# Start-up reordering of a two-stage pre-activation convolution kernel: split input semaphores, earlier weight scaling, statistics matmuls moved within the group loop

A Trainium2 kernel in raw Bass, reviewed for correctness before it was run.

## The reference

~~~python
import numpy as np
import jax
import jax.numpy as jnp
def _softmax(x, axis=-1):
    return jax.nn.softmax(x, axis=axis)
def _gelu(x):
    return jax.nn.gelu(x, approximate=True)
def _silu(x):
    return jax.nn.silu(x)
def _sigmoid(x):
    return jax.nn.sigmoid(x)
def _layernorm(x, axis=-1, eps=1e-05):
    m = jnp.mean(x, axis=axis, keepdims=True)
    v = jnp.var(x, axis=axis, keepdims=True)
    return (x - m) / jnp.sqrt(v + eps)
def _scatter_add(tgt, idx, src, axis=0):
    return tgt.at[idx].add(src)
def _segment_sum(src, seg, n):
    return jax.ops.segment_sum(src, seg, n)
kernel_name = 'mk_conv_preact_d2_conv_nchw256_r2_dc9fe8'
def setup_inputs(seed: int=0):
    np.random.seed(seed)
    _w = jnp.asarray
    def _rec_inputs():
        import jax
        import jax.numpy as jnp
        _gk = jax.random.key(seed)
        x = -0.000125 + 0.9999 * jax.random.normal(jax.random.fold_in(_gk, 1), (2, 128, 128, 128), jnp.float32)
        return x
    x = _rec_inputs()
    def _L0_conv_setup():
        import jax, jax.numpy as jnp
        import numpy as np
        B, N, D = (2, 128, 128)
        key = jax.random.key(seed)
        ks = jax.random.split(key, 9)
        s = 1.0 / np.sqrt(D)
        return {'pair_repr': jax.random.normal(ks[0], (B, N, N, D), dtype=jnp.float32), 'Wa': jax.random.uniform(ks[1], (D, D), jnp.float32, -s, s), 'ba': jax.random.uniform(ks[2], (D,), jnp.float32, -s, s), 'Wb': jax.random.uniform(ks[3], (D, D), jnp.float32, -s, s), 'bb': jax.random.uniform(ks[4], (D,), jnp.float32, -s, s), 'Wg': jax.random.uniform(ks[5], (D, D), jnp.float32, -s, s), 'bg': jax.random.uniform(ks[6], (D,), jnp.float32, -s, s), 'Wo': jax.random.uniform(ks[7], (D, D), jnp.float32, -s, s), 'bo': jax.random.uniform(ks[8], (D,), jnp.float32, -s, s)}
    _L0_conv_all = _L0_conv_setup()
    _L0_conv_in = {k: v for k, v in _L0_conv_all.items() if k in ('Wa', 'ba', 'Wb', 'bb', 'Wg', 'bg', 'Wo', 'bo')}
    del _L0_conv_all
    def _L1_conv_setup():
        import jax, jax.numpy as jnp
        import numpy as np
        B, C, O, H, W = (8, 128, 128, 32, 32)
        K = 3
        def _bilinear_gather(x, py, px):
            Bb, Cc, Hh, Ww = x.shape
            y0f = jnp.floor(py)
            x0f = jnp.floor(px)
            wy = (py - y0f).reshape(Bb, 1, -1)
            wx = (px - x0f).reshape(Bb, 1, -1)
            y0 = y0f.astype(jnp.int32)
            x0 = x0f.astype(jnp.int32)
            flat = x.reshape(Bb, Cc, Hh * Ww)
            def gather(yi, xi):
                valid = (yi >= 0) & (yi < Hh) & (xi >= 0) & (xi < Ww)
                yc = jnp.clip(yi, 0, Hh - 1)
                xc = jnp.clip(xi, 0, Ww - 1)
                idx = (yc * Ww + xc).reshape(Bb, 1, -1)
                g = jnp.take_along_axis(flat, jnp.broadcast_to(idx, (Bb, Cc, idx.shape[-1])), axis=2)
                return g * valid.reshape(Bb, 1, -1).astype(x.dtype)
            v00 = gather(y0, x0)
            v01 = gather(y0, x0 + 1)
            v10 = gather(y0 + 1, x0)
            v11 = gather(y0 + 1, x0 + 1)
            return v00 * (1 - wy) * (1 - wx) + v01 * (1 - wy) * wx + v10 * wy * (1 - wx) + v11 * wy * wx
        key = jax.random.key(seed)
        k1, k2, k3 = jax.random.split(key, 3)
        x = jax.random.normal(k1, (B, C, H, W), dtype=jnp.float32)
        w_off = jax.random.normal(k2, (2 * K * K, C, K, K), dtype=jnp.float32) * 0.01
        b_off = jnp.zeros((2 * K * K,), dtype=jnp.float32)
        bound = float(np.sqrt(6.0 / (C * K * K + O * K * K)))
        w_def = jax.random.uniform(k3, (O, C, K, K), dtype=jnp.float32, minval=-bound, maxval=bound)
        return {'x': x, 'w_off': w_off, 'b_off': b_off, 'w_def': w_def}
    _L1_conv_all = _L1_conv_setup()
    _L1_conv_in = {k: v for k, v in _L1_conv_all.items() if k in ('w_off', 'b_off', 'w_def')}
    del _L1_conv_all
    return {'x': x, 'L0_conv_Wa': _L0_conv_in['Wa'], 'L0_conv_ba': _L0_conv_in['ba'], 'L0_conv_Wb': _L0_conv_in['Wb'], 'L0_conv_bb': _L0_conv_in['bb'], 'L0_conv_Wg': _L0_conv_in['Wg'], 'L0_conv_bg': _L0_conv_in['bg'], 'L0_conv_Wo': _L0_conv_in['Wo'], 'L0_conv_bo': _L0_conv_in['bo'], 'L1_conv_w_off': _L1_conv_in['w_off'], 'L1_conv_b_off': _L1_conv_in['b_off'], 'L1_conv_w_def': _L1_conv_in['w_def']}
def reference(x, L0_conv_Wa, L0_conv_ba, L0_conv_Wb, L0_conv_bb, L0_conv_Wg, L0_conv_bg, L0_conv_Wo, L0_conv_bo, L1_conv_w_off, L1_conv_b_off, L1_conv_w_def):
    import jax
    import jax.numpy as jnp
    def _L0_conv_ref(pair_repr, Wa, ba, Wb, bb, Wg, bg, Wo, bo):
        import jax, jax.numpy as jnp
        import numpy as np
        B, N, D = (2, 128, 128)
        a = pair_repr @ Wa + ba
        b = pair_repr @ Wb + bb
        g = jax.nn.sigmoid(pair_repr @ Wg + bg)
        ab = jnp.einsum('bijk,bikl->bijl', a, b)
        return g * ab @ Wo + bo
    def _L1_conv_ref(x, w_off, b_off, w_def):
        import jax, jax.numpy as jnp
        import numpy as np
        B, C, O, H, W = (8, 128, 128, 32, 32)
        K = 3
        def _bilinear_gather(x, py, px):
            Bb, Cc, Hh, Ww = x.shape
            y0f = jnp.floor(py)
            x0f = jnp.floor(px)
            wy = (py - y0f).reshape(Bb, 1, -1)
            wx = (px - x0f).reshape(Bb, 1, -1)
            y0 = y0f.astype(jnp.int32)
            x0 = x0f.astype(jnp.int32)
            flat = x.reshape(Bb, Cc, Hh * Ww)
            def gather(yi, xi):
                valid = (yi >= 0) & (yi < Hh) & (xi >= 0) & (xi < Ww)
                yc = jnp.clip(yi, 0, Hh - 1)
                xc = jnp.clip(xi, 0, Ww - 1)
                idx = (yc * Ww + xc).reshape(Bb, 1, -1)
                g = jnp.take_along_axis(flat, jnp.broadcast_to(idx, (Bb, Cc, idx.shape[-1])), axis=2)
                return g * valid.reshape(Bb, 1, -1).astype(x.dtype)
            v00 = gather(y0, x0)
            v01 = gather(y0, x0 + 1)
            v10 = gather(y0 + 1, x0)
            v11 = gather(y0 + 1, x0 + 1)
            return v00 * (1 - wy) * (1 - wx) + v01 * (1 - wy) * wx + v10 * wy * (1 - wx) + v11 * wy * wx
        x = jax.nn.relu(x)
        offset = jax.lax.conv_general_dilated(x, w_off, (1, 1), ((1, 1), (1, 1)), dimension_numbers=('NCHW', 'OIHW', 'NCHW')) + b_off[None, :, None, None]
        Bb, Cc, Hh, Ww = x.shape
        Ho, Wo = (offset.shape[2], offset.shape[3])
        K2 = K * K
        off = offset.reshape(Bb, K2, 2, Ho, Wo)
        ky, kx = jnp.meshgrid(jnp.arange(K), jnp.arange(K), indexing='ij')
        ky = ky.reshape(-1).astype(x.dtype)
        kx = kx.reshape(-1).astype(x.dtype)
        base_y = jnp.arange(Ho, dtype=x.dtype)[None, :, None] - 1.0 + ky[:, None, None]
        base_x = jnp.arange(Wo, dtype=x.dtype)[None, None, :] - 1.0 + kx[:, None, None]
        py = base_y + off[:, :, 0]
        px = base_x + off[:, :, 1]
        samp = _bilinear_gather(x, py, px).reshape(Bb, Cc, K2, Ho, Wo)
        out = jnp.einsum('bckhw,ock->bohw', samp, w_def.reshape(w_def.shape[0], Cc, K2))
        return out
    def _gn(v, G=32, eps=1e-05):
        B_, C_, H_, W_ = v.shape
        g = v.reshape(B_, G, C_ // G, H_, W_)
        m = jnp.mean(g, axis=(2, 3, 4), keepdims=True)
        s = jnp.var(g, axis=(2, 3, 4), keepdims=True)
        return ((g - m) / jnp.sqrt(s + eps)).reshape(v.shape)
    def _ln_c(v, eps=1e-06):
        m = jnp.mean(v, axis=1, keepdims=True)
        s = jnp.var(v, axis=1, keepdims=True)
        return (v - m) / jnp.sqrt(s + eps)
    def _ln_t(v, eps=1e-05):
        m = jnp.mean(v, axis=-1, keepdims=True)
        s = jnp.var(v, axis=-1, keepdims=True)
        return (v - m) / jnp.sqrt(s + eps)
    def _to_tokens(v):
        B_, C_, H_, W_ = v.shape
        return v.reshape(B_, C_, H_ * W_).transpose(0, 2, 1)
    def _from_tokens(t, like):
        B_, C_, H_, W_ = like.shape
        return t.transpose(0, 2, 1).reshape(B_, C_, H_, W_)
    x = x + _L0_conv_ref(_gn(x), L0_conv_Wa, L0_conv_ba, L0_conv_Wb, L0_conv_bb, L0_conv_Wg, L0_conv_bg, L0_conv_Wo, L0_conv_bo)
    x = x + _L1_conv_ref(_gn(x), L1_conv_w_off, L1_conv_b_off, L1_conv_w_def)
    return x
_drawn_inputs = setup_inputs
def setup_inputs(seed=0):
    import zlib
    import numpy as np
    out = dict(_drawn_inputs(seed))
    spreads = {'L1_conv_b_off': (0.0, 0.1)}
    factors = {'L0_conv_bg': 3.142}
    for name, (base, spread) in spreads.items():
        noise = np.random.default_rng([zlib.crc32(name.encode()), seed]).standard_normal(out[name].shape)
        drawn = base * np.exp(spread * noise) if base else spread * noise
        out[name] = jnp.asarray(drawn.astype(out[name].dtype))
    for name, factor in factors.items():
        out[name] = (out[name] * factor).astype(out[name].dtype)
    return out
~~~

## The kernel before

This version passed the check below.

Parts that the change does not touch are left out, as marked.

~~~python
from contextlib import ExitStack
import concourse.bass as bass
from concourse import mybir
IMGS, CH, HH, WW = 2, 128, 128, 128
P = 128
GC = 4
GROUPS = IMGS * CH // GC
GPI = CH // GC
FG = GC * WW
TAPS, NOFF = 9, 18
REACH = 2
MARGIN = REACH + 1
BR, WC, UW = 8, 4, 64
HR = BR // 2
RPI, SIDES = HH // BR, WW // UW
BPI = RPI * SIDES
BANDS = IMGS * BPI
CENTERS = UW + 2
CW = CENTERS * HR
WINDOWS = -(-CENTERS // WC)
STEPS = WINDOWS - 1
WIN = WC * HR
SRC_R, SRC_C = BR + 2 * MARGIN, WC + 2 * REACH
NEAR_R = HR + 2 * REACH
COPIES = 2
WPIX = SRC_R * SRC_C
PADR = HH + 2 * MARGIN
ZC = (WINDOWS - 1) * WC + SRC_C
PADC = WW - UW + ZC
RB = 4
BLOCKS = -(-PADR // RB)
RING = 11
AHEAD = 3
BW = BR * UW
TGROUPS = -(-WINDOWS // 4)
BELOW_ALL = -1e30
EPS = 1e-5
TINY = 1e-30
ALU = mybir.AluOpType
ACT = mybir.ActivationFunctionType
AX = mybir.AxisListType
# ... lines 42 to 46 left out
CROWS = 4
RAMPS = 3
Y_ROWS, X_ROWS = SRC_R * TAPS, SRC_C * TAPS
RAW_AT = 96
CONST_AT = RAW_AT + NOFF
BIAS_AT = CONST_AT + 2 + RAMPS
BIAS_PARTS = 3
SUM_ROWS = BIAS_AT + BIAS_PARTS
TROWS = 3
HALF = BW // 2
CHUNK = TROWS * HALF
PIECES = 2 * TAPS // TROWS
IN_OFF = 16 * 3
SUMS = 32 + NOFF
EDGES = 4
IN_SELECT, SELECT_STEPS = 16 * (29 + BIAS_PARTS), 9
BIAS_STEPS, BIAS_SPLITS = 8, 5
BAND_STEPS, ROW_STEPS = 12, 2 + 4 * TAPS
ABG_STEPS = 11
W_STEPS = 16
FINAL_STEPS = 14
KROWS = CONE + CROWS
AXIS_ROWS = 32
OWN = 3 * TAPS
PIXEL_SCALE, WEIGHT_TOP = 128.0, 8192.0
DEF, OFF = 0, 1
# ... lines 73 to 85 left out
def preact_conv_kernel(nc, x, Wa, ba, Wb, bb, Wg, bg, Wo, bo, w_off, b_off, w_def,
                       ident_d, group_mask_d, select_d, select_all_d, coords_d, out):
    with ExitStack() as ctx:
        def sb(name, shape, dt=F32):
            return ctx.enter_context(nc.sbuf_tensor(name, shape, dt))
        def sem(name):
            return ctx.enter_context(nc.semaphore(name))
        x1_pad = nc.dram_tensor("x1_pad", [IMGS, CH, BLOCKS * RB, PADC], F32, kind="Internal").ap()
        hat_y = nc.dram_tensor("hat_y", [AHEAD, TROWS, SRC_R * COPIES, 2, CHUNK], F32,
                               kind="Internal").ap()
        hat_x = nc.dram_tensor("hat_x", [AHEAD, SRC_C, TROWS, 2, CHUNK], F32,
                               kind="Internal").ap()
        pairs = [ctx.enter_context(nc.psum_tensor(f"pair{i}", [P, 2, 512], F32)) for i in range(2)]
        bank = [pairs[0][:, 0], pairs[0][:, 1], pairs[1][:, 0], pairs[1][:, 1]]
        bank += [ctx.enter_context(nc.psum_tensor(f"bank{i}", [P, 512], F32))[:]
                 for i in range(4, 8)]
        XR, BATCH = 8, 4
        ident = sb("ident", [P, P])
        group_mask = sb("group_mask", [P, GPI])
        average = sb("average", [P, P])
        ones_row = sb("ones_row", [1, P])
        minus_half = sb("minus_half", [P, BATCH])
        minus_one = sb("minus_one", [P, 3])
        abg_space = sb("abg_space", [P, 6 * P])
        w_abg = abg_space[:, 0:3 * P].rearrange("p (j c) -> p j c", j=3)
        w_abg_hi, w_abg_lo = (abg_space[:, 3 * (i + 2) * P // 2:3 * (i + 3) * P // 2].bitcast(F16)
                              .rearrange("p (j c) -> p j c", j=3) for i in range(2))
        abg_most, abg_top = sb("abg_most", [P, 3]), sb("abg_top", [1, 3])
        abg_top_all, abg_scale, abg_unscale = (
            sb(n, [P, 3]) for n in ("abg_top_all", "abg_scale", "abg_unscale"))
        w_o = sb("w_o", [P, P])
        bias_a, bias_g = sb("bias_a", [P, 1]), sb("bias_g", [P, 1])
        row_b, row_o = sb("row_b", [1, P]), sb("row_o", [1, P])
# ... lines 119 to 128 left out
        XA = 6
# ... lines 130 to 195 left out
                      .rearrange("p (i c) -> p i c", i=BIAS_PARTS))
        far_band = sb("far_band", [BANDS, 1])
        far_any = sb("far_any", [1, 1])
        flags = sb("flags", [1, BANDS], I32)
        any_flag = sb("any_flag", [1, 1], I32)
        norm_now = sb("norm_now", [P, 2])
        band_row = sb("band_row", [P, 1])
        row_shift = sb("row_shift", [P, 1])
        middle = ramps[0:NOFF]
        parts = sb("parts", [P, BW], BF16)
        offs, rest = hy_far[0:NOFF, 0], hy_far[0:NOFF, 1]
        row_in, row_z, row_zT = (hy_far[:, 2, i * P:(i + 1) * P] for i in range(3))
        far_dist, far_hats = hx_far[:, 0:2], hx_far[:, 2:4]
        samples, far_weights = (weights[:, i].rearrange("p k c -> p (k c)")[:, 0:TAPS * BW]
                                .rearrange("p (k c) -> p k c", k=TAPS) for i in range(2))
        far_weights = far_weights[:, 0]
        in_f32 = sem("in_f32")
        in_off = sem("in_off")
        in_def = sem("in_def")
        const_set = sem("const_set")
        cleared = sem("cleared")
        in_select = sem("in_select")
        in_bias = sem("in_bias")
        bias_set = sem("bias_set")
        bias_placed = sem("bias_placed")
        select_set = sem("select_set")
        rows_spread = sem("rows_spread")
        rows_copied = sem("rows_copied")
        x_in = [sem(f"x_in{s}") for s in range(XR)]
        x1_out = [sem(f"x1_out{s}") for s in range(BATCH)]
        pad_set = sem("pad_set")
        pad_out = sem("pad_out")
        bn_done = sem("bn_done")
        centring_set = sem("centring_set")
        mv_ready = sem("mv_ready")
        mean_summed = sem("mean_summed")
# ... lines 232 to 330 left out
        B_T, B_A, B_B, B_G, B_AB, B_O, B_ST, B_W = range(8)
# ... lines 332 to 334 left out
        B_OFF, B_CONV, B_ZT, B_S = 0, 2, 3, (4, 5, 6, 7)
# ... lines 336 to 348 left out
        ORDER = [(step[0], int(step[1:])) for step in (
# ... lines 350 to 360 left out
        def bands(eng, stages):
            ahead = {"c": -1, "s": 0, "k": 1, "T": 1, "z": 2, "h": 3, "O": 3, "P": 3, "Q": 3,
                     "G": 3, "R": 3, "p": 3, "r": 3}
            for n in range(-AHEAD, BANDS + 1):
                for kind, j in ORDER:
                    m = n + ahead[kind]
                    if kind in stages and 0 <= m < BANDS:
                        stages[kind](m, m % 2, j)
        block = ctx.enter_context(nc.Block())
        @block.sync
        def _(sp):
            def load_x(g, s):
                wait(sp, x_turned, g - XR + 1)
                wait(sp, xbo_ready, g - XR + 1)
                sp.dma_start(xg[:, s, :].rearrange("p (f w) -> p f w", f=GC),
                             x_groups[bass.ds(g, 1)].rearrange("g h f w -> (g h) f w")
                             ).then_inc(x_in[s], 16)
            for g in range(BATCH):
                load_x(g, g)
            for dst, src in ((w_abg[:, 0], Wa), (w_abg[:, 1], Wb), (w_abg[:, 2], Wg), (w_o[:], Wo),
                             (bias_a[:], ba.rearrange("(p a) -> p a", a=1)),
                             (bias_g[:], bg.rearrange("(p a) -> p a", a=1)),
                             (row_b[:], bb.rearrange("(a p) -> a p", a=1)),
                             (row_o[:], bo.rearrange("(a p) -> a p", a=1)),
                             (ident[:], ident_d), (group_mask[:], group_mask_d)):
                sp.dma_start(dst, src).then_inc(in_f32, 16)
            for g in range(BATCH, XR):
                load_x(g, g)
            sp.dma_start(w_offs, w_off).then_inc(in_off, 16)
            sp.wait_ge(cleared, 3)
            sp.dma_start(bias_off[0:NOFF, :],
                         b_off.rearrange("(p a) -> p a", a=1)).then_inc(in_off, 16)
            sp.dma_start(parts[CONE:KROWS, :], coords_d).then_inc(in_off, 16)
            sp.dma_start(w_defs, w_def).then_inc(in_def, 16)
            sp.dma_start(select_all, select_all_d).then_inc(in_def, 16)
            sp.wait_ge(select_set, 2)
            sp.dma_start(ramps[CONST_AT:CONST_AT + 1, :], coords_d[0:1]).then_inc(in_select, 16)
            def load_ramp(row, of, columns, source):
                for h in range(2):
                    sp.dma_start(
                        ramps[row:row + 1, :].rearrange("p (w h r) -> p h w r", h=2, r=HR)
                        [:, h, columns],
# ... lines 403 to 462 left out
            def group(g, s):
# ... lines 464 to 467 left out
                if isinstance(g, int) and g == GROUPS - XR:
                    sp.wait_ge(bias_set, BIAS_STEPS)
                    for i in range(BIAS_PARTS):
                        sp.dma_start(select[BIAS_AT + i:BIAS_AT + i + 1],
                                     bias_parts[:, i].rearrange("p (a c) -> p a c", a=2)
                                     ).then_inc(bias_placed, 16)
                if not isinstance(g, int) or g + XR < GROUPS:
                    load_x(g + XR, s)
                if not isinstance(g, int) or g > 0:
                    store_x1(g - 1, (s - 1) % XR)
                if isinstance(g, int):
# ... lines 479 to 559 left out
                with sp.Fori(0, HH) as h:
                    sp.wait_ge(g_row_ready, n * HH + h + 1)
                    sp.dma_start(row_in, x1_pad[bass.ds(img, 1), :, bass.ds(h + MARGIN, 1),
                                                   MARGIN:MARGIN + WW]
                                 .rearrange("b c r w -> (b c) (r w)")).then_inc(g_row_in, 16)
                sp.wait_ge(g_y_ready, n + 1)
                sp.dma_start(out[bass.ds(img, 1), :, bass.ds(b * BR, BR), side * UW:(side + 1) * UW]
                             .rearrange("b c r w -> (b c) r w"),
                             y[:, 0, 0:BW].rearrange("p (r w) -> p r w", r=BR)).then_inc(g_y_out, 16)
                sp.wait_ge(g_y_out, 16 * n + 16)
                after_wait(sp)
            general(sp, far_band_io, ((g_raw_in, 16), (g_res_in, 16), (g_row_in, 16 * HH),
                                      (g_y_out, 16)), reload_weights)
        @block.tensor
        def _(pe):
            pe.wait_ge(const_set, 2)
            def spread_rows():
                pe.wait_ge(in_f32, 160)
                nc.tensor.matmul(bank[B_B][:, 0:P], ones_row[:], row_b[:], start=True, stop=True)
                nc.tensor.matmul(bank[B_B][:, P:2 * P], ones_row[:], row_o[:], start=True,
                                 stop=True).then_inc(rows_spread, 1)
            def mean_sum(c, s):
                wait(pe, mv_ready, BATCH * (c + 1))
                wait(pe, nb_ready, c)
                nc.tensor.matmul(devs_of, centring, mv[:, s, :, 0], start=True, stop=True)
                nc.tensor.matmul(sums, average[:], mv[:, s], start=True,
                                 stop=False).then_inc(mean_summed, 1)
            def var_sum(c, s):
                wait(pe, dev2_ready, c + 1)
                nc.tensor.matmul(variances, average[:], dev2[:, s], start=False,
                                 stop=True).then_inc(var_summed, 1)
            def turn(g, s):
                wait(pe, xT_ready, g)
                if isinstance(g, int):
                    pe.wait_ge(x_in[s], 16 * (g // XR + 1))
                else:
                    pe.wait_ge(x_in[s], (g - s) * (16 // XR) + 16)
                for f in range(GC):
                    mm = nc.tensor.transpose(bank[B_T][:, f * P:(f + 1) * P],
                                             xg[:, s, f * WW:(f + 1) * WW], ident[:])
                mm.then_inc(x_turned, 1)
            def gate(g):
                wait(pe, gated_ready, g + 1)
                wait(pe, x1_ready, g)
                for f in range(GC):
                    mm = nc.tensor.matmul(bank[B_O][:, f * P:(f + 1) * P],
                                          gated[:, f * P:(f + 1) * P], w_o[:],
                                          start=True, stop=True)
                mm.then_inc(o_done, 1)
            pe.wait_ge(centring_set, 1)
            mean_sum(0, 0)
            var_sum(0, 0)
            spread_rows()
            pe.wait_ge(abg, 2)
            for j in range(3):
                mm = nc.tensor.transpose(bank[B_W][0:1, j * P:(j + 1) * P], abg_most[:, j:j + 1],
                                         ident[:])
            mm.then_inc(abg, 1)
            turn(0, 0)
            pe.wait_ge(abg, 4)
            nc.tensor.matmul(bank[B_W][:, 0:3], ones_row[:], abg_top[:], start=True,
                             stop=True).then_inc(abg, 1)
            pe.wait_ge(abg, ABG_STEPS)
            def group(g, s):
                known = isinstance(g, int)
                pe.wait_ge(xT_hi_ready, g + 1)
                wait(pe, aT_ready, g)
                wait(pe, gT_ready, g)
                for b, j in ((B_A, 0), (B_G, 2)):
                    nc.tensor.matmul(bank[b], w_abg_hi[:, j], xT_hi[:], start=True, stop=False)
                    nc.tensor.matmul(bank[b], w_abg_lo[:, j], xT_hi[:], start=False, stop=False)
                ahead = batch_ahead(g, s)
                if ahead:
                    mean_sum(*ahead)
                if not known or g + 1 < GROUPS:
                    turn(g + 1, (s + 1) % XR)
                pe.wait_ge(xT_lo_ready, g + 1)
                nc.tensor.matmul(bank[B_A], w_abg_hi[:, 0], xT_lo[:], start=False,
                                 stop=True).then_inc(a_done, 1)
                wait(pe, bm_ready, g)
                if known and g == 0:
                    pe.wait_ge(rows_copied, 1)
                for f in range(GC):
                    columns = slice(f * P, (f + 1) * P)
                    for i, (part, w) in enumerate(((xT_hi, w_abg_hi), (xT_hi, w_abg_lo),
                                                   (xT_lo, w_abg_hi))):
                        mm = nc.tensor.matmul(bank[B_B][:, columns], part[:, columns], w[:, 1],
                                              start=(i == 0), stop=(i == 2))
                mm.then_inc(b_done, 1)
                if ahead:
                    var_sum(*ahead)
                nc.tensor.matmul(bank[B_G], w_abg_hi[:, 2], xT_lo[:], start=False,
                                 stop=True).then_inc(g_done, 1)
                if not known or g > 0:
                    gate(g - 1)
                pe.wait_ge(aT_ready, g + 1)
                pe.wait_ge(bm_ready, g + 1)
                wait(pe, gated_ready, g)
                for f in range(GC):
                    mm = nc.tensor.matmul(bank[B_AB][:, f * P:(f + 1) * P],
                                          bm[:, f * P:(f + 1) * P], aT[:, f * P:(f + 1) * P],
                                          start=True, stop=True)
                mm.then_inc(ab_done, 1)
                if known and g == 4:
                    pe.wait_ge(scaling, 4)
                    for j in (DEF, OFF):
                        mm = nc.tensor.transpose(bank[B_W][0:1, j * P:(j + 1) * P],
                                                 w_most[:, j:j + 1], ident[:])
                    mm.then_inc(scaling, 1)
                elif known and g == 6:
                    pe.wait_ge(scaling, 6)
                    nc.tensor.matmul(bank[B_W][:, 0:2], ones_row[:], w_top[:], start=True,
                                     stop=True).then_inc(scaling, 1)
# ... lines 673 to 721 left out
            def turn_windows(n, u, g):
# ... lines 723 to 729 left out
                for w in ws:
                    mm = nc.tensor.transpose(
                        bank[B_ZT][0:WPIX, (w % 4) * P:(w % 4 + 1) * P],
                        z[:, u, w].rearrange("p r c -> p (r c)"),
                        ident[:])
                mm.then_inc(z_turned, 1)
            def convolve_offsets(left):
# ... lines 737 to 770 left out
            nc.tensor.transpose(bank[B_OFF][0:BANDS, 0:P], farthest[:],
                                ident[:]).then_inc(far_step, 1)
            pe.wait_ge(far_step, 3)
            nc.tensor.transpose(bank[B_OFF][0:1, 0:BANDS], far_band[:],
                                ident[0:BANDS, 0:BANDS]).then_inc(far_step, 1)
            def far_band_products(img, b, side, n):
                pe.wait_ge(g_w_in, 48)
# ... lines 778 to 781 left out
                with pe.Fori(0, HH) as h:
                    row = n * HH + h
                    pe.wait_ge(g_row_ready, row + 2)
                    nc.tensor.transpose(bank[B_CONV][:, 0:P], row_z,
                                        ident[:]).then_inc(g_row_turned, 1)
                    for k in range(TAPS):
                        for d in range(2):
# ... lines 789 to 794 left out
                        pe.wait_ge(g_weights_ready, row * TAPS + k + 1)
                        nc.tensor.matmul(bank[B_S[0]], row_zT, far_weights, start=True,
                                         stop=True).then_inc(g_sampled, 1)
                pe.wait_ge(g_added, (n + 1) * HH * TAPS)
                for k in range(TAPS):
                    mm = nc.tensor.matmul(bank[B_CONV], w_defs[:, k, :], samples[:, k, :],
                                          start=(k == 0), stop=(k == TAPS - 1))
                mm.then_inc(g_conv_done, 1)
                pe.wait_ge(g_conv_done, n + 1)
                after_wait(pe)
            general(pe, far_band_products,
                    ((g_off_done, 1), (g_row_turned, HH), (g_coord_done, HH * TAPS),
                     (g_sampled, HH * TAPS), (g_conv_done, 1)))
        @block.scalar
        def _(act):
            act.wait_ge(const_set, 3)
            nc.scalar.activation(sigmoid_of[:], minus_half[:, 0:1], ACT.Sigmoid)
            act.wait_ge(in_f32, 160)
            def norm_x(g, s):
                wait(act, x_turned, g + 1)
                if isinstance(g, int):
                    act.wait_ge(nb_ready, g // BATCH + 1)
                else:
                    act.wait_ge(nb_ready, (g - s) // BATCH + s // BATCH + 1)
                wait(act, xT_lo_ready, g)
                nc.scalar.activation(xT[:], bank[B_T], ACT.Identity,
                                     bias=nbias[:, s // BATCH, s % BATCH:s % BATCH + 1],
                                     scale=rstd[:, s // BATCH, s % BATCH:s % BATCH + 1]
                                     ).then_inc(xT_ready, 1)
            def high_x(g):
                wait(act, xT_ready, g + 1)
                wait(act, g_done, g)
                nc.scalar.copy(xT_hi[:], xT[:]).then_inc(xT_hi_ready, 1)
            def square_deviations(c, s):
                act.wait_ge(mean_summed, c + 1)
# ... lines 830 to 833 left out
            def group(g, s):
                ahead = not isinstance(g, int) or g + 1 < GROUPS
                if ahead:
                    norm_x(g + 1, (s + 1) % XR)
                if batch_ahead(g, s):
# ... lines 839 to 841 left out
                nc.scalar.activation(aT[:], bank[B_A], ACT.Identity, bias=bias_a[:],
                                     scale=abg_unscale[:, 0:1]).then_inc(aT_ready, 1)
                if ahead:
                    high_x(g + 1)
                act.wait_ge(g_done, g + 1)
# ... lines 847 to 871 left out
            def cast_z(n, u, half):
# ... lines 873 to 883 left out
                whole = min(BR + 2, RING * RB - at)
                for r0, r1, src in ((0, whole, at), (whole, BR + 2, 0)):
                    if r0 == r1:
                        continue
                    done = nc.scalar.activation(
                        z_near[:, :, r0:r1],
                        raw[:, src:src + r1 - r0, left:left + UW + 2].rearrange("p r w -> p w r"),
                        ACT.Relu,
                        bias=norm_band[:, 1].rearrange("p b n -> p (b n)")[:, n:n + 1],
# ... lines 893 to 933 left out
        def _(dve):
# ... lines 935 to 961 left out
                    dve.wait_ge(x1_out[r], (g - r) * (16 // BATCH))
                h = x1g[:, r, :, MARGIN:MARGIN + WW]
                nc.vector.tensor_tensor(
                    h, bank[B_O].rearrange("p (f w) -> p f w", f=GC),
                    x_bo[:, s % 2, :].rearrange("p (f w) -> p f w", f=GC),
                    ALU.add).then_inc(x1_ready, 1)
                dve.wait_ge(x1_ready, g + 1)
                nc.vector.bn_stats(s6[:, r, :], h).then_inc(bn2_done, 1)
            def x1_means(g, s):
                nc.vector.bn_aggr(mv1[:, s // BATCH, s % BATCH, :],
                                  s6[:, s % BATCH, :]).then_inc(mv1_ready, 1)
            def keep_x1_means(g, s):
                dve.wait_ge(mv1_ready, g + 1)
                nc.vector.tensor_copy(
                    mv2[:, bass.ds(g - (BATCH - 1), BATCH), :].rearrange("p g k -> p (g k)"),
                    mv1[:, s // BATCH].rearrange("p g k -> p (g k)")).then_inc(mv2_ready, BATCH)
            def largest_abg():
                dve.wait_ge(in_f32, 160)
                nc.vector.scalar_tensor_tensor(out=w_abg_work[:], in0=w_abg[:], scalar=-1.0,
                                               in1=w_abg[:], op0=ALU.mult,
                                               op1=ALU.max).then_inc(abg, 1)
                dve.wait_ge(abg, 1)
                nc.vector.tensor_reduce(abg_most[:], w_abg_work[:], AX.X,
                                        ALU.max).then_inc(abg, 1)
            def scale_abg():
                dve.wait_ge(abg, 3)
                nc.vector.tensor_reduce(
                    abg_top[:], bank[B_W][0:1, 0:3 * P].rearrange("p (j c) -> p j c", j=3),
                    AX.X, ALU.max).then_inc(abg, 1)
                dve.wait_ge(abg, 5)
                nc.vector.tensor_scalar(abg_top_all[:], bank[B_W][:, 0:3], TINY, None,
                                        ALU.max).then_inc(abg, 1)
                dve.wait_ge(abg, 7)
                nc.vector.tensor_scalar(abg_unscale[:], abg_top_all[:],
                                        1 / (PIXEL_SCALE * WEIGHT_TOP), None, ALU.mult)
                for j in range(3):
                    ins = nc.vector.tensor_scalar(w_abg_work[:, j], w_abg[:, j],
                                                  abg_scale[:, j:j + 1], WEIGHT_TOP, ALU.mult,
                                                  ALU.mult)
                ins.then_inc(abg, 2)
                dve.wait_ge(abg, 9)
                nc.vector.tensor_copy(w_abg_hi[:], w_abg_work[:]).then_inc(abg, 1)
                dve.wait_ge(abg, 10)
                nc.vector.tensor_tensor(w_abg_lo[:], w_abg_work[:], w_abg_hi[:],
                                        ALU.subtract).then_inc(abg, 1)
            def scale_weights(g):
                if g == 2:
                    dve.wait_ge(in_def, 32)
                    dve.wait_ge(in_off, IN_OFF)
                    for j in (DEF, OFF):
# ... lines 1012 to 1019 left out
                elif g == 4:
# ... lines 1021 to 1032 left out
                    for q in range(0, RAW_AT, 32):
                        nc.vector.tensor_copy(chosen[q:q + 32, 1, RAW_AT:RAW_AT + NOFF],
                                              ident[q:q + 32, q:q + NOFF]).then_inc(select_set, 1)
                elif g == 5:
                    dve.wait_ge(scaling, 5)
# ... lines 1038 to 1040 left out
                elif g == 7:
                    dve.wait_ge(scaling, 7)
                    nc.vector.tensor_scalar(w_top_all[:], bank[B_W][:, 0:2], TINY, None,
                                            ALU.max).then_inc(scaling, 1)
                elif g == GROUPS - 4:
                    dve.wait_ge(in_select, IN_SELECT + 16)
                    nc.vector.tensor_copy(select[0:BIAS_AT], chosen[0:BIAS_AT])
                    nc.vector.memset(offs_parts[:], 0.0).then_inc(select_set, 1)
                elif g == GROUPS - 3:
                    dve.wait_ge(select_set, SELECT_STEPS - 1)
                    nc.vector.tensor_copy(offs_parts[RAW_AT:SUM_ROWS, :],
                                          ramps[RAW_AT:SUM_ROWS, :]).then_inc(select_set, 1)
            for g in range(XA):
                row_stats(g, g)
                dve.wait_ge(bn_done, g + 1)
                row_means(g, g)
                if g == 0:
                    dve.wait_ge(in_f32, 160)
                    dve.wait_ge(const_set, 1)
                    nc.vector.tensor_tensor(centring, ident[:], average[:],
                                            ALU.subtract).then_inc(centring_set, 1)
                if g == BATCH - 1:
                    variance(0, 0)
                    largest_abg()
                    norm_bias(0, 0)
                    dve.wait_ge(rows_spread, 1)
                    nc.vector.tensor_copy(all_b[:], bank[B_B][:, 0:P])
                    nc.vector.tensor_copy(all_o[:], bank[B_B][:, P:2 * P]
                                          ).then_inc(rows_copied, 1)
                    dve.wait_ge(rows_copied, 1)
                    dve.wait_ge(cleared, 3)
                    scale_abg()
            def group(g, s):
                known = isinstance(g, int)
                ahead = not known or g + XA < GROUPS
                t = (s + XA) % XR
                behind = not known or g > 0
                batch = batch_ahead(g, s)
                dve.wait_ge(b_done, g + 1)
                wait(dve, ab_done, g)
                nc.vector.scalar_tensor_tensor(
                    out=bm[:].rearrange("p (f l) -> p f l", f=GC),
                    in0=bank[B_B].rearrange("p (f l) -> p f l", f=GC),
                    scalar=abg_unscale[:, 1:2],
                    in1=all_b[:].rearrange("p (f l) -> p f l", f=1).broadcast_to([P, GC, P]),
                    op0=ALU.mult, op1=ALU.add).then_inc(bm_ready, 1)
                if ahead:
                    row_stats(g + XA, t)
                if batch:
                    variance(*batch)
                if behind:
                    if ahead:
                        dve.wait_ge(bn_done, g + XA + 1)
                    add_x(g - 1, (s - 1) % XR)
                if ahead:
                    if not behind:
                        dve.wait_ge(bn_done, g + XA + 1)
                    row_means(g + XA, t)
# ... lines 1099 to 1107 left out
                if behind:
                    x1_means(g - 1, (s - 1) % XR)
                    if s % BATCH == 0:
                        keep_x1_means(g - 1, (s - 1) % XR)
                if known:
                    scale_weights(g)
            over(dve, XR, XR, GROUPS, XR, group)
# ... lines 1115 to 1132 left out
            for j, per_group in enumerate((vare2[:], mg2[:, :, 0])):
                nc.vector.tensor_tensor(
                    picked[:, j], per_group.rearrange("p (b g) -> p b g", b=IMGS),
                    group_mask[:].rearrange("p (b g) -> p b g", b=1)
                    .broadcast_to([P, IMGS, GPI]), ALU.mult).then_inc(final, 1)
            dve.wait_ge(final, 8)
# ... lines 1139 to 1198 left out
            def add_x1(n, u, k):
# ... lines 1200 to 1208 left out
                for h in range(2):
                    cut = min(max(whole - h * HR, 0), HR)
                    for r0, r1 in ((0, cut), (cut, HR)):
                        if r0 == r1:
                            continue
                        src = (at + h * HR + r0) % (RING * RB)
                        added = nc.vector.scalar_tensor_tensor(
                            out=to[:, h * HR + r0:h * HR + r1, left:left + UW],
                            in0=of[:, h, r0:r1], scalar=unscale[:, DEF:DEF + 1],
                            in1=raw[:, src:src + r1 - r0, MARGIN + left:MARGIN + left + UW],
                            op0=ALU.mult, op1=ALU.add)
                added.then_inc(y_ready, 1)
# ... lines 1221 to 1323 left out
        @block.gpsimd
        def _(pool):
            nc.gpsimd.memset(minus_one[:], -1.0).then_inc(cleared, 1)
            nc.gpsimd.memset(bias_off[:], 0.0)
            nc.gpsimd.memset(parts[:], 0.0).then_inc(cleared, 1)
            nc.gpsimd.memset(chosen, 0.0).then_inc(select_set, 1)
            nc.gpsimd.memset(ramps[:], 0.0).then_inc(select_set, 1)
            nc.gpsimd.memset(pad_rows, BELOW_ALL).then_inc(pad_set, 1)
            nc.gpsimd.memset(farthest[:], 0.0)
            nc.gpsimd.memset(woff[:], 0.0)
            nc.gpsimd.memset(bias_row, 0.0).then_inc(bias_set, 1)
            nc.gpsimd.memset(x1g, BELOW_ALL).then_inc(cleared, 1)
            pool.wait_ge(const_set, 3)
            def inverse_root(c, s):
                pool.wait_ge(vare_ready, c + 1)
                nc.gpsimd.tensor_tensor(rstd[:, s], vare[:, s], minus_half[:, 0:BATCH],
                                        ALU.pow).then_inc(rstd_ready, 1)
            inverse_root(0, 0)
            pool.wait_ge(rows_copied, 1)
            pool.wait_ge(abg, 6)
            nc.gpsimd.tensor_tensor(abg_scale[:], abg_top_all[:], minus_one[:],
                                    ALU.pow).then_inc(abg, 1)
            def low_x(g):
                wait(pool, xT_hi_ready, g + 1)
                nc.gpsimd.tensor_tensor(xT_lo[:], xT[:], xT_hi[:],
                                        ALU.subtract).then_inc(xT_lo_ready, 1)
            low_x(0)
            def split_bias(step):
                if step == 0:
                    pool.wait_ge(in_bias, 16)
                    of = bias_row[:, P + RAW_AT:P + CONST_AT]
                    nc.gpsimd.tensor_copy(
                        bias_row[:, 0:Y_ROWS].rearrange("p (g o k) -> p g o k", g=TROWS, k=TROWS),
                        of.rearrange("p (g k d o) -> p g d o k", g=TROWS, k=TROWS, o=1)[:, :, 0]
                        .broadcast_to([1, TROWS, SRC_R, TROWS])).then_inc(bias_set, 1)
                    nc.gpsimd.tensor_copy(
                        bias_row[:, P:P + X_ROWS].rearrange("p (o k) -> p o k", k=TAPS),
                        of.rearrange("p (k d o) -> p d o k", d=2, o=1)[:, 1]
                        .broadcast_to([1, SRC_C, TAPS])).then_inc(bias_set, 1)
                pool.wait_ge(bias_set, step + 3)
                left = bias_row if step < 2 else bias_rest
                if step % 2 == 0:
# ... lines 1366 to 1369 left out
            def group(g, s):
                if not isinstance(g, int) or g + 1 < GROUPS:
                    low_x(g + 1)
                if batch_ahead(g, s):
                    inverse_root(*batch_ahead(g, s))
                if isinstance(g, int):
                    pool.wait_ge(x_in[s], 16 * (g // XR + 1))
                else:
                    pool.wait_ge(x_in[s], (g - s) * (16 // XR) + 16)
                wait(pool, x1_ready, g - 1)
                nc.gpsimd.tensor_tensor(
                    x_bo[:, s % 2, :].rearrange("p (f w) -> p f w", f=GC),
# ... lines 1382 to 1387 left out
                if step == 0:
                    pool.wait_ge(scaling, 8)
                    nc.gpsimd.tensor_tensor(w_scale[:], w_top_all[:], minus_one[:, 0:2],
                                            ALU.pow).then_inc(scaling, 1)
                elif step == 1:
                    pool.wait_ge(scaling, 9)
                    for j in (DEF, OFF):
                        nc.gpsimd.tensor_scalar(
                            w_work[j], w_flat[j], w_scale[:, j:j + 1], WEIGHT_TOP,
                            ALU.mult, ALU.mult).then_inc(scaling, 1)
                elif step == 2:
                    pool.wait_ge(scaling, 11)
                    for j in (DEF, OFF):
                        nc.gpsimd.tensor_copy(w_his[j], w_split[j]).then_inc(scaling, 1)
                elif step == 3:
                    pool.wait_ge(scaling, 13)
                    for j in (DEF, OFF):
                        nc.gpsimd.tensor_tensor(w_los[j], w_split[j], w_his[j],
                                                ALU.subtract).then_inc(scaling, 1)
                    nc.gpsimd.tensor_scalar(
                        unscale[:], w_top_all[:], 1 / (PIXEL_SCALE * WEIGHT_TOP), None,
                        ALU.mult).then_inc(scaling, 1)
            over(pool, XR, XR, GROUPS, XR, group)
            pool.wait_ge(final, 10)
            nc.gpsimd.tensor_tensor(norm_c[:, 0, :], stats_c[:, 0, :], minus_half[:, 0:IMGS],
                                    ALU.pow).then_inc(final, 1)
# ... lines 1414 to 1418 left out
            def weigh(n, u, i):
                pool.wait_ge(hat_in[i], 32 * n + 32)
                if i == 0:
                    wait(pool, sampled, STEPS * (n - 1))
                if i == 0 and n == 0:
                    pool.wait_ge(off_split, 2)
                if i == 0 and n > 0:
                    wait(pool, off_split, min(n + 2, BANDS))
                first = weights[0:WPIX, u, i * TROWS, :]
                to = bass.AP(tensor=first.tensor, offset=first.offset,
# ... lines 1429 to 1432 left out
            def low_offsets(n, u, _):
                pool.wait_ge(off_high, n + 1)
                wait(pool, located, n)
                if n >= 2:
                    pool.wait_ge(weights_ready, PIECES * (n - 1))
                else:
                    pool.wait_ge(edges_set, EDGES)
                nc.gpsimd.tensor_tensor(offs_parts[64:64 + SUMS, :], offs_sum[0:SUMS, :],
                                        offs_parts[0:SUMS, :], ALU.subtract).then_inc(off_split, 1)
            bands(pool, {"k": weigh, "p": low_offsets})
def kernel(x, L0_conv_Wa, L0_conv_ba, L0_conv_Wb, L0_conv_bb, L0_conv_Wg, L0_conv_bg, L0_conv_Wo,
           L0_conv_bo, L1_conv_w_off, L1_conv_b_off, L1_conv_w_def):
# ... lines 1445 to 1448 left out
    chan = np.arange(CH)
    group_mask = (chan[:, None] // GC == np.arange(GPI)[None]).astype(np.float32)
    select = np.zeros((2 * AXIS_ROWS, TAPS, WPIX), np.float32)
    select_all = np.zeros((P, NOFF, P), np.float32)
# ... lines 1453 to 1467 left out
    arrays = {
        "x": x, "Wa": L0_conv_Wa, "ba": L0_conv_ba, "Wb": L0_conv_Wb, "bb": L0_conv_bb,
        "Wg": L0_conv_Wg, "bg": L0_conv_bg, "Wo": L0_conv_Wo, "bo": L0_conv_bo,
        "w_off": np.asarray(L1_conv_w_off).reshape(NOFF, CH, TAPS).transpose(1, 2, 0),
        "b_off": L1_conv_b_off,
        "w_def": np.asarray(L1_conv_w_def).reshape(P, CH, TAPS).transpose(1, 2, 0),
        "ident": np.eye(P, dtype=np.float32), "group_mask": group_mask,
        "select": select.astype(ml_dtypes.bfloat16),
        "select_all": select_all.astype(ml_dtypes.bfloat16), "coords": coords,
# ... lines 1477 to 1479 left out
    args = [nc.dram_tensor(n, a.shape, mybir.dt.from_np(a.dtype), kind="ExternalInput").ap()
            for n, a in arrays.items()]
    out = nc.dram_tensor("out", (IMGS, CH, HH, WW), F32, kind="ExternalOutput").ap()
# ... lines 1483 to 1485 left out
~~~

## The change

The change shortens the prologue and takes statistics work off the critical path of the group loop. The three gate and projection weights and the identity get their own semaphores, `in_w` and `in_ident`, and load right after the first x group, so the largest weight is found while the other groups arrive. `scale_abg` is split so that `top_abg` runs before the first variance, and Pool computes `abg_scale` before the first inverse root. In each group the PE now turns the next x block before the batch's mean matmul and issues the variance matmul after the gate product.

~~~diff
--- before.py
+++ after.py
@@ -209,8 +209,10 @@
         samples, far_weights = (weights[:, i].rearrange("p k c -> p (k c)")[:, 0:TAPS * BW]
                                 .rearrange("p (k c) -> p k c", k=TAPS) for i in range(2))
         far_weights = far_weights[:, 0]
         in_f32 = sem("in_f32")
+        in_w = sem("in_w")
+        in_ident = sem("in_ident")
         in_off = sem("in_off")
         in_def = sem("in_def")
         const_set = sem("const_set")
         cleared = sem("cleared")
@@ -374,16 +376,20 @@
                 wait(sp, xbo_ready, g - XR + 1)
                 sp.dma_start(xg[:, s, :].rearrange("p (f w) -> p f w", f=GC),
                              x_groups[bass.ds(g, 1)].rearrange("g h f w -> (g h) f w")
                              ).then_inc(x_in[s], 16)
-            for g in range(BATCH):
+            load_x(0, 0)
+            for dst, src in ((w_abg[:, 0], Wa), (w_abg[:, 1], Wb), (w_abg[:, 2], Wg)):
+                sp.dma_start(dst, src).then_inc(in_w, 16)
+            sp.dma_start(ident[:], ident_d).then_inc(in_ident, 16)
+            for g in range(1, BATCH):
                 load_x(g, g)
-            for dst, src in ((w_abg[:, 0], Wa), (w_abg[:, 1], Wb), (w_abg[:, 2], Wg), (w_o[:], Wo),
+            for dst, src in ((w_o[:], Wo),
                              (bias_a[:], ba.rearrange("(p a) -> p a", a=1)),
                              (bias_g[:], bg.rearrange("(p a) -> p a", a=1)),
                              (row_b[:], bb.rearrange("(a p) -> a p", a=1)),
                              (row_o[:], bo.rearrange("(a p) -> a p", a=1)),
-                             (ident[:], ident_d), (group_mask[:], group_mask_d)):
+                             (group_mask[:], group_mask_d)):
                 sp.dma_start(dst, src).then_inc(in_f32, 16)
             for g in range(BATCH, XR):
                 load_x(g, g)
             sp.dma_start(w_offs, w_off).then_inc(in_off, 16)
@@ -573,9 +579,9 @@
         @block.tensor
         def _(pe):
             pe.wait_ge(const_set, 2)
             def spread_rows():
-                pe.wait_ge(in_f32, 160)
+                pe.wait_ge(in_f32, 96)
                 nc.tensor.matmul(bank[B_B][:, 0:P], ones_row[:], row_b[:], start=True, stop=True)
                 nc.tensor.matmul(bank[B_B][:, P:2 * P], ones_row[:], row_o[:], start=True,
                                  stop=True).then_inc(rows_spread, 1)
             def mean_sum(c, s):
@@ -605,21 +611,22 @@
                     mm = nc.tensor.matmul(bank[B_O][:, f * P:(f + 1) * P],
                                           gated[:, f * P:(f + 1) * P], w_o[:],
                                           start=True, stop=True)
                 mm.then_inc(o_done, 1)
-            pe.wait_ge(centring_set, 1)
-            mean_sum(0, 0)
-            var_sum(0, 0)
-            spread_rows()
+            pe.wait_ge(in_ident, 16)
             pe.wait_ge(abg, 2)
             for j in range(3):
                 mm = nc.tensor.transpose(bank[B_W][0:1, j * P:(j + 1) * P], abg_most[:, j:j + 1],
                                          ident[:])
             mm.then_inc(abg, 1)
             turn(0, 0)
+            pe.wait_ge(centring_set, 1)
+            mean_sum(0, 0)
             pe.wait_ge(abg, 4)
             nc.tensor.matmul(bank[B_W][:, 0:3], ones_row[:], abg_top[:], start=True,
                              stop=True).then_inc(abg, 1)
+            var_sum(0, 0)
+            spread_rows()
             pe.wait_ge(abg, ABG_STEPS)
             def group(g, s):
                 known = isinstance(g, int)
                 pe.wait_ge(xT_hi_ready, g + 1)
@@ -627,13 +634,13 @@
                 wait(pe, gT_ready, g)
                 for b, j in ((B_A, 0), (B_G, 2)):
                     nc.tensor.matmul(bank[b], w_abg_hi[:, j], xT_hi[:], start=True, stop=False)
                     nc.tensor.matmul(bank[b], w_abg_lo[:, j], xT_hi[:], start=False, stop=False)
+                if not known or g + 1 < GROUPS:
+                    turn(g + 1, (s + 1) % XR)
                 ahead = batch_ahead(g, s)
                 if ahead:
                     mean_sum(*ahead)
-                if not known or g + 1 < GROUPS:
-                    turn(g + 1, (s + 1) % XR)
                 pe.wait_ge(xT_lo_ready, g + 1)
                 nc.tensor.matmul(bank[B_A], w_abg_hi[:, 0], xT_lo[:], start=False,
                                  stop=True).then_inc(a_done, 1)
                 wait(pe, bm_ready, g)
@@ -645,14 +652,14 @@
                                                    (xT_lo, w_abg_hi))):
                         mm = nc.tensor.matmul(bank[B_B][:, columns], part[:, columns], w[:, 1],
                                               start=(i == 0), stop=(i == 2))
                 mm.then_inc(b_done, 1)
-                if ahead:
-                    var_sum(*ahead)
                 nc.tensor.matmul(bank[B_G], w_abg_hi[:, 2], xT_lo[:], start=False,
                                  stop=True).then_inc(g_done, 1)
                 if not known or g > 0:
                     gate(g - 1)
+                if ahead:
+                    var_sum(*ahead)
                 pe.wait_ge(aT_ready, g + 1)
                 pe.wait_ge(bm_ready, g + 1)
                 wait(pe, gated_ready, g)
                 for f in range(GC):
@@ -808,9 +815,9 @@
         @block.scalar
         def _(act):
             act.wait_ge(const_set, 3)
             nc.scalar.activation(sigmoid_of[:], minus_half[:, 0:1], ACT.Sigmoid)
-            act.wait_ge(in_f32, 160)
+            act.wait_ge(in_f32, 96)
             def norm_x(g, s):
                 wait(act, x_turned, g + 1)
                 if isinstance(g, int):
                     act.wait_ge(nb_ready, g // BATCH + 1)
@@ -975,23 +982,24 @@
                 nc.vector.tensor_copy(
                     mv2[:, bass.ds(g - (BATCH - 1), BATCH), :].rearrange("p g k -> p (g k)"),
                     mv1[:, s // BATCH].rearrange("p g k -> p (g k)")).then_inc(mv2_ready, BATCH)
             def largest_abg():
-                dve.wait_ge(in_f32, 160)
+                dve.wait_ge(in_w, 48)
                 nc.vector.scalar_tensor_tensor(out=w_abg_work[:], in0=w_abg[:], scalar=-1.0,
                                                in1=w_abg[:], op0=ALU.mult,
                                                op1=ALU.max).then_inc(abg, 1)
                 dve.wait_ge(abg, 1)
                 nc.vector.tensor_reduce(abg_most[:], w_abg_work[:], AX.X,
                                         ALU.max).then_inc(abg, 1)
-            def scale_abg():
+            def top_abg():
                 dve.wait_ge(abg, 3)
                 nc.vector.tensor_reduce(
                     abg_top[:], bank[B_W][0:1, 0:3 * P].rearrange("p (j c) -> p j c", j=3),
                     AX.X, ALU.max).then_inc(abg, 1)
                 dve.wait_ge(abg, 5)
                 nc.vector.tensor_scalar(abg_top_all[:], bank[B_W][:, 0:3], TINY, None,
                                         ALU.max).then_inc(abg, 1)
+            def scale_abg():
                 dve.wait_ge(abg, 7)
                 nc.vector.tensor_scalar(abg_unscale[:], abg_top_all[:],
                                         1 / (PIXEL_SCALE * WEIGHT_TOP), None, ALU.mult)
                 for j in range(3):
@@ -1054,23 +1062,25 @@
                 row_stats(g, g)
                 dve.wait_ge(bn_done, g + 1)
                 row_means(g, g)
                 if g == 0:
-                    dve.wait_ge(in_f32, 160)
+                    largest_abg()
+                    dve.wait_ge(in_ident, 16)
                     dve.wait_ge(const_set, 1)
                     nc.vector.tensor_tensor(centring, ident[:], average[:],
                                             ALU.subtract).then_inc(centring_set, 1)
                 if g == BATCH - 1:
+                    top_abg()
                     variance(0, 0)
-                    largest_abg()
                     norm_bias(0, 0)
+                    dve.wait_ge(cleared, 3)
+                    scale_abg()
+                    dve.wait_ge(in_f32, 96)
                     dve.wait_ge(rows_spread, 1)
                     nc.vector.tensor_copy(all_b[:], bank[B_B][:, 0:P])
                     nc.vector.tensor_copy(all_o[:], bank[B_B][:, P:2 * P]
                                           ).then_inc(rows_copied, 1)
                     dve.wait_ge(rows_copied, 1)
-                    dve.wait_ge(cleared, 3)
-                    scale_abg()
             def group(g, s):
                 known = isinstance(g, int)
                 ahead = not known or g + XA < GROUPS
                 t = (s + XA) % XR
@@ -1337,13 +1347,13 @@
             def inverse_root(c, s):
                 pool.wait_ge(vare_ready, c + 1)
                 nc.gpsimd.tensor_tensor(rstd[:, s], vare[:, s], minus_half[:, 0:BATCH],
                                         ALU.pow).then_inc(rstd_ready, 1)
-            inverse_root(0, 0)
-            pool.wait_ge(rows_copied, 1)
             pool.wait_ge(abg, 6)
             nc.gpsimd.tensor_tensor(abg_scale[:], abg_top_all[:], minus_one[:],
                                     ALU.pow).then_inc(abg, 1)
+            inverse_root(0, 0)
+            pool.wait_ge(rows_copied, 1)
             def low_x(g):
                 wait(pool, xT_hi_ready, g + 1)
                 nc.gpsimd.tensor_tensor(xT_lo[:], xT[:], xT_hi[:],
                                         ALU.subtract).then_inc(xT_lo_ready, 1)
~~~

## The check

The check is the build for the chip, then a run in the instruction-level simulator with its race detector on. The run must end, and the outputs must be finite and agree with the reference within bounds. The ways it can end:

A. it passes
B. a data race: two accesses to the same memory (SBUF, PSUM or DRAM) that nothing orders, a PSUM bank conflict among them
C. a semaphore race: a wait that different increments can meet, or an increment or clear that is not ordered with a wait and can change what the wait sees
D. deadlock or hang: instructions wait on each other for ever, whether the build finds the cycle, the simulator stops, or the run times out
E. NaN or inf turns up in an output or on the way
F. wrong values: finite, but they differ from the reference by more than the check allows
G. a read of memory that was never written or still holds another tile's data, or an access out of bounds
H. the build refuses the kernel: no space, an operand or instruction that the hardware rules do not allow, or a check of the builder such as low-precision accumulation
I. the chip stops the program with an error

## The review, before the run

**Input counts.** `in_f32` now has six loads (w_o, bias_a, bias_g, row_b, row_o, group_mask), which is 96. `in_w` has three, 48. `in_ident` has one, 16. Every visible wait asks for the full total.
- PE waits for `in_ident` before its first transpose and for 96 in `spread_rows`, before `w_o` is used.
- ACT waits for 96 before its biases.
- DVE waits for 48, 16 and 96 before `w_abg`, `ident` and `group_mask`.

**The `abg` chain.** DVE makes 1 and 2, PE 3, DVE 4, PE 5, DVE 6, Pool 7, DVE 9, 10 and 11. Each step waits for the one before, so no two increments compete for a wait.

**Prologue deadlock.** `top_abg` needs 5 from PE. PE first runs `mean_sum(0, 0)`, which needs `mv_ready` 4, and `row_means(3, 3)` precedes `top_abg`. `variance` needs `var_sum`, whose own wait needs only ACT and which stands on PE behind the wait for `abg` 4, met by `top_abg` before `variance`. `norm_bias` needs Pool's `inverse_root`, which now follows `abg` 6. There is no cycle.

**PSUM.**
- The other six banks are filled across all 512 columns, so the statistics sit in B_ST. DVE's read of B_W for `abg_top` can therefore overlap `mean_sum` safely.
- On PE, the open sum in B_ST is crossed only by matmuls to other banks.
- B_B is read for `all_b` after `abg` 11 now, but PE still has `pe.wait_ge(rows_copied, 1)` before rewriting it.

**Group loop.** `var_sum` now follows `gate(g - 1)`. That gate needs `gated_ready` g and `x1_ready` g-1. The latter comes from DVE's group g-1, and the former must be available before `add_x(g - 1)`, with no visible production inside group g ahead of it. DVE's wait in `variance` therefore closes no loop. `turn` depends only on `xT_ready` and `x_in`.

**Scratch.** `w_abg_work` is written, reduced and later rewritten by DVE, with `abg` waits between. Its aliases, if any, are not visible. Numerics are unchanged.

**Least trusted place: `minus_one` on Pool.** Pool writes it first: `nc.gpsimd.memset(minus_one[:], -1.0).then_inc(cleared, 1)`. Pool reads it in `tensor_tensor(abg_scale[:], abg_top_all[:], minus_one[:], ALU.pow)`.

Program order alone is not treated as enough in this kernel. Pool waits on its own increments elsewhere: `pool.wait_ge(scaling, 9)` waits for Pool's own `w_scale`, and 11 waits for its own `w_work`. The Trainium skill's GPSIMD Engine Reference likewise says consecutive Pool instructions are no barrier between the cores and asks for a wait on the producer's semaphore. Here each core reads its own partitions, so the hazard on silicon is weaker, but a detector that wants a semaphore edge still finds none.

Before the change the edge went through DVE: memset, `cleared`, `dve.wait_ge(cleared, 3)`, `scale_abg` up to the increment to 6, then `pool.wait_ge(abg, 6)`. Only Pool reads `minus_one` in the visible code, so its increment of `cleared` serves this path.

After the change the increment to 6 is in `top_abg`, while `dve.wait_ge(cleared, 3)` stands later, before the remaining `scale_abg`. Everything that leads to 6 comes from `in_w`, `in_ident`, `const_set`, `x_in`, `bn_done`, `centring_set`, `mv_ready` and PE. None of these depends on Pool. `pool.wait_ge(const_set, 3)` does not help, since no increment of it follows a wait for `cleared`. `rows_copied`, which now does follow `cleared` 3, is waited for only after the pow.

The read of `minus_one` is therefore unordered against its memset. In time the memset is long finished, so values would be right, but a happens-before detector should report the pair. Waiting for `cleared` 3 on Pool before the pow, or on DVE before `top_abg`, restores the edge.

Chances: A 24, B 65, C 3, D 4, E 1, F 1, G 1, H 1, I 0.

Forecast: B

## The result

The version failed with a data race.

~~~text
RaceCondition: Single-core race (core 0)
READ(minus_one) without proper synchronization with prior op WRITE(minus_one) which is Pool instruction #5, but this READ is only synchronized with Pool instructions through #4.
Prior Instruction I-21093 :  PL Memset out=[dt.float32@minus_one_set:[[3, 128], [1, 3]]] mode=Const constant=3212836864  update:S[cleared]++1
Current Instruction I-21105 :  PL TensorTensor wait:S[abg]>=6 out=[dt.float32@abg_scale_set:[[3, 128], [1, 3]]] in=[dt.float32@abg_top_all_set:[[3, 128], [1, 3]], dt.float32@minus_one_set:[[3, 128], [1, 3]]] op=AluOpType.pow  update:S[abg]++1
  F
~~~

## The repair

A later version passed the same check. Against the failing version:

~~~diff
--- before.py
+++ after.py
@@ -1342,18 +1342,19 @@
             nc.gpsimd.memset(farthest[:], 0.0)
             nc.gpsimd.memset(woff[:], 0.0)
             nc.gpsimd.memset(bias_row, 0.0).then_inc(bias_set, 1)
             nc.gpsimd.memset(x1g, BELOW_ALL).then_inc(cleared, 1)
             pool.wait_ge(const_set, 3)
             def inverse_root(c, s):
                 pool.wait_ge(vare_ready, c + 1)
                 nc.gpsimd.tensor_tensor(rstd[:, s], vare[:, s], minus_half[:, 0:BATCH],
                                         ALU.pow).then_inc(rstd_ready, 1)
+            pool.wait_ge(cleared, 3)
             pool.wait_ge(abg, 6)
             nc.gpsimd.tensor_tensor(abg_scale[:], abg_top_all[:], minus_one[:],
                                     ALU.pow).then_inc(abg, 1)
             inverse_root(0, 0)
             pool.wait_ge(rows_copied, 1)
             def low_x(g):
                 wait(pool, xT_hi_ready, g + 1)
                 nc.gpsimd.tensor_tensor(xT_lo[:], xT[:], xT_hi[:],
                                         ALU.subtract).then_inc(xT_lo_ready, 1)
~~~

## Why

**The two instructions.** Pool fills the tile at the top of its block: `nc.gpsimd.memset(minus_one[:], -1.0).then_inc(cleared, 1)`. Pool later reads it in `nc.gpsimd.tensor_tensor(abg_scale[:], abg_top_all[:], minus_one[:],` with `ALU.pow`. Both are on Pool. The detector does not take program order on Pool as an ordering, so it wants a chain of semaphores from the memset's completion to the read.

**The chain before the change.** It ran through DVE.
- The memset raises `cleared`. The three Pool increments of it bring it to 3.
- DVE executes `dve.wait_ge(cleared, 3)` and only then calls `scale_abg()`.
- The old `scale_abg` held the `tensor_scalar` into `abg_top_all`, which raises `abg` to 6.
- Pool passes `pool.wait_ge(abg, 6)` and runs the pow.

No printed line names `minus_one` as the reason for DVE's wait, yet that wait carried Pool's own ordering.

**What the change did.** It cut `scale_abg` in two. The increment to 6 went into `top_abg`, which runs at the start of the `g == BATCH - 1` branch. `dve.wait_ge(cleared, 3)` went after `norm_bias(0, 0)`, in front of what remained of `scale_abg`. So `abg` reaches 6 before DVE has looked at `cleared`.

The steps that lead to 6 rest on the weights, the identity, x loads, DVE statistics and PE work. None of the printed ones waits for Pool's memset. The report agrees: the read has `wait:S[abg]>=6` and "is only synchronized with Pool instructions through #4", while the memset is #5.

**Why `rows_copied` does not help.** In the new order its increment does follow DVE's `cleared` wait. Pool, however, waits for it after the pow. It could not stay ahead of the pow either: DVE raises `rows_copied` after `scale_abg`, which waits for `abg` 7, and 7 comes from the pow itself. Keeping it there would have been a deadlock (not run).

**The repair.** One line is added, `pool.wait_ge(cleared, 3)`, just before `pool.wait_ge(abg, 6)`. The three increments of `cleared` belong to memsets that Pool issued earlier, so the wait cannot block for ever. Three is also the total in the printed code, so no partial count can meet it. This is a real wait for completion, so it cures the missing order and does not merely quiet the report.

It is the only line in which the passing version differs. The new `in_w` and `in_ident`, the smaller `in_f32` counts, the moved PE matmuls and the new place of `var_sum` are therefore no part of the fault. DVE's own `cleared` wait also stays where the change put it.

Moving `dve.wait_ge(cleared, 3)` ahead of `top_abg()` should restore the old chain too, but that was not run.

**Not settled.** The report does not say what Pool instructions #1 to #4 are. No run shows whether the pow would ever have read a wrong value.

## On a chip

Harm on a chip is unlikely here but is not excluded by anything shown. The Trainium skill's GPSIMD Engine Reference describes the stale read for partitions that a different core wrote in the preceding Pool instruction, whereas here each core reads its own partitions of `minus_one`, nine other memsets lie between in the code, and the pow also waits for `abg` 6. This rests on that page and the code; no chip run is shown.

## The review in hindsight

The review was right, and its least trusted place is the pair the tool named. The deciding step was to ask what had ordered `minus_one` before the change and to find that the edge went through DVE: "After the change the increment to 6 is in `top_abg`, while `dve.wait_ge(cleared, 3)` stands later". It then checked the other candidates, `const_set` and `rows_copied`, and saw that neither closed the gap. The first of its two proposed repairs is the line that was added; the second was not run.

It also settled beforehand that Pool's program order would not count, from the waits that Pool makes on its own increments of `scaling`.

One sentence goes further than its evidence: "In time the memset is long finished, so values would be right". That is a plausible guess about timing which no line enforces and no run tested; it did not affect the forecast.

## What to carry to other kernels

When a semaphore increment is moved ahead of a wait on the same engine, list everything that wait used to guarantee to the engines that listen to the increment. An engine's own earlier write may be ordered for it only by a round trip through another engine, so splitting the other engine's function can break it. For every constant set by a memset at start-up, trace a semaphore chain from the memset to its first read on each engine that reads it, the writing engine included, and put a direct wait in front of the read if the chain depends on unrelated work.
